# Chunked multi-head retention with gated output and a block-quantized linear layer

A Trainium2 kernel in raw Bass, and a series of changes to it. Each change is traced through the code, then its result is given.

The kernel walks 4096 tokens in eight groups of 512, with four bodies to a group and two head pairs to a body, through the phases START, FIRST, SECOND, MIDDLE and TAIL. START and FIRST also scale the k, v, q and g weights, split them into high and low fp16 parts and store the parts in DRAM, from which later bodies fetch them into `wring`. The tensor engine fills the PSUM banks `mm`, `tp`, `sc` and `ao` with projections, transposes, retention scores and output products, while the scalar and vector engines evacuate and normalize them and GpSimd gates and adds biases. The sync engine issues the DMAs, including the transposing ones. All order between the engines comes from explicit semaphores; for most of those named in `PER`, `at` computes the target counts from the phase, the body and the use.

## The inputs

The reference program's inputs, by name, type and shape:

~~~text
L0_attn_x: float32 [4, 1024, 1024]
L0_attn_Wq: float32 [1024, 1024]
L0_attn_bq: float32 [1024]
L0_attn_Wk: float32 [1024, 1024]
L0_attn_bk: float32 [1024]
L0_attn_Wv: float32 [1024, 1024]
L0_attn_bv: float32 [1024]
L0_attn_Wg: float32 [1024, 1024]
L0_attn_bg: float32 [1024]
L0_attn_Wo: float32 [1024, 1024]
L0_attn_bo: float32 [1024]
L0_attn_gn_w: float32 [1024]
L0_attn_gn_b: float32 [1024]
L0_attn_decay: float32 [16]
L0_ffn_weight: float32 [1024, 1024]
L0_ffn_bias: float32 [1024]
L0_ffn_x_tensor_scale: float32 []
~~~

## The kernel

This version passes the check below. Parts that the changes do not touch are left out, as marked.

~~~python
from contextlib import ExitStack
import numpy as np
import concourse.bass as bass
from concourse import mybir
F32 = mybir.dt.float32
F16 = mybir.dt.float16
BF16 = mybir.dt.bfloat16
I32 = mybir.dt.int32
ALU = mybir.AluOpType
ACT = mybir.ActivationFunctionType
AX_X = mybir.AxisListType.X
ds = bass.ds
P = 128
BATCH, SEQ, E = 4, 1024, 1024
HEADS = 16
HD = E // HEADS
PAIRS = HEADS // 2
KT = E // P
HK = KT // 2
GROUP = 512
CH = GROUP // P
GROUPS = BATCH * SEQ // GROUP
VW = HD + 1
SUB = 64
SUBS = GROUP // SUB
BLK = 16
NB = GROUP // BLK
EPS = 1e-5
EXP_BITS = 0x7F800000
F8_MAX, F4_MAX = 448.0, 6.0
RSQRT_SEED = 0x5F3759DF
ROOT_BIAS = float(127 << 22)
MATS = ("k", "v", "q", "g")
SLICES = 2 * len(MATS)
BATCHES = PAIRS // 2 + 1
F_TILES = ((0, 1, 2), (3, 4, 5), (6, 7), ())
CONST_WIDTHS = (("ident", P), ("ages", SUB), ("causal", SUB), ("pos", P), ("dec_h", HEADS), ("dec_c", PAIRS),
                ("left", 1), ("ts", 1), ("bias", 4 * PAIRS), ("gnp", 2 * (PAIRS + 1)))
CONSTS = {name: (sum(n for _, n in CONST_WIDTHS[:i]), n) for i, (name, n) in enumerate(CONST_WIDTHS)}
NCONST = sum(n for _, n in CONST_WIDTHS)
START, FIRST, SECOND, MIDDLE, TAIL = range(5)
BODIES = (0, CH, CH, CH * (GROUPS - 2), CH)
PER = {
# ... lines 44 to 62 left out
DMA = {"xq_moved", "xqf_moved", "f_loaded", "x_moved", "x_loaded", "res_loaded", "out_stored", "late_stored", "w_k", "w_v", "w_q", "w_g"}
PRIMED_PE = ("mm0_full", "mm1_full", "attn_full")
PRIMED_ACT = ("mm0_free", "mm1_free", "t0_free", "t1_free", "normed")
PRIMED_DVE = ("probs_ready", "xq_ready", "f_max", "late_ready")
PRIMED_POOL = ("gated", "y_ready", "xlo_ready")
PRIMED_SP = ("out_stored", "late_stored", "xq_moved", "xqf_moved", "x_moved")
PRIMED = PRIMED_PE + PRIMED_ACT + PRIMED_DVE + PRIMED_POOL + PRIMED_SP
def at(name, phase, body, k):
    unit = 16 if name in DMA else 1
    if phase == START:
        return ((name in PRIMED) + k) * unit
    base = PER[name][START] + sum(PER[name][f] * BODIES[f] for f in range(FIRST, phase))
    return body * (PER[name][phase] * unit) + (base + k) * unit
def bank_uses(phase):
    t0 = ("k0", "u0", "v1", "u1", "g1")
    t1 = ("v0", "k1", "g0")
    return {n: (0, i + 1) for i, n in enumerate(t0)} | {n: (1, i + 1) for i, n in enumerate(t1)}
def mm_use(u, n):
    return 2 * u + 1 + n // 2
# ... lines 82 to 93 left out
def build(nc, a):
    with ExitStack() as ctx:
        def sb(name, shape, dt=F32):
            return ctx.enter_context(nc.sbuf_tensor(name, shape, dt))
        def bank(name):
            return ctx.enter_context(nc.psum_tensor(name, [P, GROUP], F32))
# ... lines 100 to 141 left out
        xhl = sb("xhl", [P, 2, E], F16)
        ftile = sb("ftile", [P, E])
        xqf = sb("xqf", [P, E], BF16)
        res = sb("res", [P, E])
        ls = sb("ls", [P, 20])
        qs = sb("qs", [P, 5, 2 * NB])
        EXTRA, FMAX = SLICES * BATCHES, SLICES * BATCHES + 5
# ... lines 149 to 159 left out
        banks = {"mm0": mm[0], "mm1": mm[1], "t0": tp[0], "t1": tp[1]}
        four = ctx.enter_context(nc.psum_tensor("four", [P, 4, GROUP], F32))
        sc = [four[:, 0], four[:, 1]]
        ao = [four[:, 2], four[:, 3]]
        s = {name: ctx.enter_context(nc.semaphore(name)) for name in PER}
        const_in = ctx.enter_context(nc.semaphore("const_in"))
        bias_in = ctx.enter_context(nc.semaphore("bias_in"))
        raw_in = [ctx.enter_context(nc.semaphore(f"raw_in{c}")) for c in range(SLICES)]
        stored = [ctx.enter_context(nc.semaphore(f"stored{c}")) for c in range(SLICES)]
        bounded = ctx.enter_context(nc.semaphore("bounded"))
        summed = ctx.enter_context(nc.semaphore("summed"))
        sums_read = ctx.enter_context(nc.semaphore("sums_read"))
        ones_set = ctx.enter_context(nc.semaphore("ones_set"))
        row_max = ctx.enter_context(nc.semaphore("row_max"))
        row_turned = ctx.enter_context(nc.semaphore("row_turned"))
        f_spread = ctx.enter_context(nc.semaphore("f_spread"))
        f_turned = ctx.enter_context(nc.semaphore("f_turned"))
        scales = ctx.enter_context(nc.semaphore("scales"))
        s["scale_step"] = ctx.enter_context(nc.semaphore("scale_step"))
        hi_done = ctx.enter_context(nc.semaphore("hi_done"))
        lo_done = ctx.enter_context(nc.semaphore("lo_done"))
        masked = ctx.enter_context(nc.semaphore("masked"))
        ages_scaled = ctx.enter_context(nc.semaphore("ages_scaled"))
        tables = ctx.enter_context(nc.semaphore("tables"))
        x_in = [ctx.enter_context(nc.semaphore(f"x_in{j}")) for j in range(CH)]
        bias_sum = ctx.enter_context(nc.semaphore("bias_sum"))
        pe_turn = ctx.enter_context(nc.semaphore("pe_turn"))
        v_ones = ctx.enter_context(nc.semaphore("v_ones"))
        raw = wf[:].rearrange("p a b -> p (a b)").bitcast(F32), yT[:, 1].rearrange("p a b c -> p (a b c)").bitcast(F32)
        raw = [raw[c // 4][:, c % 4 * E:(c % 4 + 1) * E] for c in range(SLICES)]
        def halves(b, c):
            if b == 0 and c < 4:
                return wring[:, c].rearrange("p b k x -> p b (k x)")
            return wo[:, :, c, :]
        NEXTRA = FMAX - EXTRA
        spread = gate[:].rearrange("p a b -> p (a b)")[:, 0:NEXTRA * P]
        turned = four[:, 0:2].rearrange("p b x -> p (b x)")[:, 0:NEXTRA * P]
        f_max_turned = ao[0][:, CH * VW:CH * VW + P]
        slice_sums = ao[0][:, GROUP - SLICES:GROUP]
        xs = [xt[:], probs[:].rearrange("p a b c -> p (a b c)"), ftile[:], qT[:].rearrange("p a b -> p (a b)")]
        x_banks = [four[:, 2], four[:, 3], four[:, 0], four[:, 1], tp[0], tp[1], mm[0], mm[1]]
        late_res = probs[:].rearrange("p a b c -> p (a b c)")
        def increment(bk, k):
            c = k // 2
            if k % 2 == 0:
                return tp[bk][:, c * VW:(c + 1) * VW]
            first = CH * SUB + c % 2 * VW
            return sc[c // 2][:, first:first + VW]
        block = ctx.enter_context(nc.Block())
        def waiter(eng, phase, body):
            return lambda name, k: eng.wait_ge(s[name], at(name, phase, body, k))
        @block.sync
        def _(sp):
            for name in PRIMED_SP:
                sp.sem_inc(s[name], 16)
            def load_raw(b, c):
                if b:
                    sp.wait_ge(lo_done, SLICES * (b - 1) + c + 1)
                src = a["w_o"][c * P:(c + 1) * P, :] if b == BATCHES - 1 else a["w_" + MATS[c % 4]][2 * b + c // 4]
                sp.dma_start(raw[c], src).then_inc(raw_in[c], 16)
            def store_parts(b, c):
                sp.wait_ge(lo_done, SLICES * b + c + 1)
                for r in (0, PAIRS) if b == 0 and c < 4 else (2 * b + c // 4,):
                    sp.dma_start(a["parts"][c % 4, r].rearrange("p (b x) -> p b x", b=2), halves(b, c))\
                      .then_inc(stored[c], 16)
            def wait_stored(n, r):
                b, u = (0, 0) if r == PAIRS else (r // 2, r % 2)
                sp.wait_ge(stored[4 * u + n], 16 * (b + 1 if u else b + 2))
            sp.dma_start(consts[:], a["consts"]).then_inc(const_in, 16)
            for t in range(CH):
                sp.dma_start(xs[t], a["x"][t * P:(t + 1) * P, :]).then_inc(x_in[t], 16)
            for c in range(SLICES):
                load_raw(0, c)
            for dst, name in ((out_bias[:], "bo"), (res[:], "bf")):
                sp.dma_start(dst, a[name]).then_inc(bias_in, 16)
            def body(phase, i, parity, q, group):
                w = waiter(sp, phase, i)
                rows = ds(group * GROUP - GROUP + q * P, P) if phase != FIRST else None
                def load_x(ahead):
                    first = group * GROUP + GROUP + q * P + ahead * P
                    sp.dma_start(xt[:], a["x"][ds(first, P), :]).then_inc(s["x_loaded"], 16)
                def load_f(j):
                    sp.dma_start(ftile[:], a["w_f"][ds(q * (2 * P) + j * P, P), :]).then_inc(s["f_loaded"], 16)
                def load_f_raw(t):
                    if t:
                        sp.wait_ge(s["f_max"], at("f_max", START, 0, t))
                    sp.dma_start(ftile[:], a["w_f"][t * P:(t + 1) * P, :]).then_inc(s["f_loaded"], 16)
                def move_x_parts():
                    w("xlo_ready", 1)
                    for j in range(2):
                        sp.dma_start(xnT[:, 1 - parity, j, :, ds(q * P, P)], xhl[:, j, :], transpose=True)\
                          .then_inc(s["x_moved"], 16)
                def move_x():
                    sp.dma_start(xqT[:, 1 - parity, ds(q, 1)].rearrange("p a k t -> p (a k) t"), xq[:],
                                 transpose=True).then_inc(s["xq_moved"], 16)
                def move_f(j):
                    w("xqf_ready", j + 1)
                    sp.dma_start(wf[:, :, ds(q * (2 * P) + j * P, P)], xqf[:], transpose=True)\
                      .then_inc(s["xqf_moved"], 16)
                def load_slice(u, n):
                    w(f"mm{n % 2}_full", mm_use(u, n))
                    if (phase, i, u) == (FIRST, 0, 0):
                        sp.wait_ge(stored[n], 32)
                        sp.wait_ge(lo_done, 4 + n + 1)
                        src, dst = wo[:, :, 4 + n, :], wring[:, n].rearrange("p b k x -> p b (k x)")
                    else:
                        if phase == FIRST:
                            wait_stored(n, q * 2 + u + 1)
                        src = a["parts"][n, ds(q * 2 + u + 1, 1)].rearrange("a p n -> p (a n)")
                        dst = wring[:, n].rearrange("p a b c -> p (a b c)")
                    sp.dma_start(dst, src).then_inc(s["w_" + MATS[n]], 16)
                if phase == TAIL:
                    w("attn_full", 0)
                    w("res_biased", 0)
                    sp.dma_start(late_res, a["x"][rows, :]).then_inc(s["res_loaded"], 16)
                    w("late_stored", 0)
                    sp.wait_ge(s["x_loaded"], at("x_loaded", TAIL, 0, 0))
                    sp.dma_start(xt[:], a["out"][ds(q * P, P), :]).then_inc(s["x_loaded"], 16)
                    w("late_ready", 1)
                    sp.dma_start(a["out"][ds(q * P, P), :], xt[:]).then_inc(s["late_stored"], 16)
                    w("out_ready", 1)
                    sp.dma_start(a["out"][rows, :], res[:]).then_inc(s["out_stored"], 16)
                    return
                if phase == FIRST:
                    f_tiles = iter(F_TILES[i])
                    def next_f():
                        for f in f_tiles:
                            load_f_raw(f)
                            break
                    def pass_on(slices):
                        for c in slices:
                            if i + 1 < BATCHES - 1:
                                store_parts(i + 1, c)
                            if i + 2 < BATCHES:
                                load_raw(i + 2, c)
                    for n in range(2):
# ... lines 296 to 311 left out
                    move_x()
                    load_x(1)
                    if i == 0:
                        pass_on(range(0, 4))
                    load_slice(1, 0)
                    load_slice(1, 1)
                    next_f()
                    pass_on(range(4, SLICES))
                    load_slice(1, 2)
                    next_f()
                    load_slice(1, 3)
                    return
                w("out_stored", 0)
                sp.dma_start(res[:], a["x"][rows, :]).then_inc(s["res_loaded"], 16)
                if phase == SECOND:
                    w("f_max", 0)
                    load_f(0)
                    load_slice(0, 0)
                    load_slice(0, 1)
                    move_x_parts()
                    load_slice(0, 2)
                    w("xq_ready", 1)
                    load_x(1)
                    load_slice(0, 3)
                    load_slice(1, 0)
                    load_slice(1, 1)
                    move_f(0)
                    load_f(1)
                    load_slice(1, 2)
                    load_slice(1, 3)
                    move_x()
                    w("out_ready", 1)
                    sp.dma_start(a["out"][rows, :], res[:]).then_inc(s["out_stored"], 16)
                    move_f(1)
                    return
# ... lines 347 to 353 left out
                w("out_ready", 1)
                sp.dma_start(a["out"][rows, :], res[:]).then_inc(s["out_stored"], 16)
                move_x()
            sp.wait_ge(s["xT_full"], at("xT_full", START, 0, 2))
            sp.dma_start(xt[:], a["x"][GROUP:GROUP + P, :]).then_inc(s["x_loaded"], 16)
            for c in range(4):
                load_raw(1, c)
                store_parts(0, c)
            for phase in (FIRST, SECOND, MIDDLE, TAIL):
                run_phase(sp, phase, body)
            for name in ("out_stored", "late_stored", "w_k", "w_v", "w_q", "w_g"):
                sp.wait_ge(s[name], at(name, TAIL, CH, 0))
            sp.wait_ge(s["x_loaded"], at("x_loaded", TAIL, CH, 0))
        @block.gpsimd
        def _(pool):
# ... lines 369 to 379 left out
            pool.wait_ge(bias_in, 16 * 2)
            nc.gpsimd.tensor_tensor(out_bias[:], out_bias[:], res[:], ALU.add).then_inc(bias_sum, 1)
            def body(phase, i, parity, q, group):
                w = waiter(pool, phase, i)
                def split(n, full, parts):
                    w("mm0_free", n)
                    nc.gpsimd.tensor_tensor(parts[:, 1], full, parts[:, 0], ALU.subtract)\
                      .then_inc(s["kq_split"], 1)
                def decay_q(u):
                    w("kq_split", 2 * u + 2)
                    factor = qfac[:, ds(q * 2 + u, 1), :].broadcast_to([P, CH, P])
                    nc.gpsimd.tensor_tensor(qT[:, u].rearrange("p (c t) -> p c t", c=CH),
                                            qT[:, u].rearrange("p (c t) -> p c t", c=CH), factor,
                                            ALU.mult).then_inc(s["qdec_ready"], 1)
                def gate_y(u):
                    bk, use = bank_uses(phase)[f"g{u}"]
                    w(f"t{bk}_free", use)
                    w("mm1_free", mm_use(u, 3))
                    hi, lo = (yT[:, parity, j, ds(q * 2 + u, 1), :].rearrange("p a t -> p (a t)") for j in range(2))
                    nc.gpsimd.tensor_tensor(hi, gn[:], gate[:, u], ALU.mult)
                    nc.gpsimd.tensor_tensor(gate[:, u], gn[:], gate[:, u], ALU.mult).then_inc(s["gated"], 1)
                    w("gated", u + 1)
                    nc.gpsimd.tensor_tensor(lo, gate[:, u], hi, ALU.subtract).then_inc(s["y_ready"], 1)
                def x_lo():
                    w("xhi_ready", 1)
                    nc.gpsimd.tensor_tensor(xhl[:, 1], xt[:], xhl[:, 0], ALU.subtract).then_inc(s["xlo_ready"], 1)
                def add_biases():
                    w("res_loaded", 1)
                    if phase == TAIL:
                        w("out_stored", 0)
                    nc.gpsimd.tensor_tensor(res[:], late_res if phase == TAIL else res[:], out_bias[:],
                                            ALU.add).then_inc(s["res_biased"], 1)
                if phase == TAIL:
# ... lines 413 to 423 left out
                gate_y(0)
                if phase == SECOND:
                    add_biases()
                gate_y(1)
            for phase in (FIRST, SECOND, MIDDLE, TAIL):
                run_phase(pool, phase, body)
        @block.scalar
        def _(act):
            for name in PRIMED_ACT:
                act.sem_inc(s[name], 1)
            act.wait_ge(const_in, 16)
            nc.scalar.activation(kfac[:], dec_h, ACT.Exp, scale=left)
            nc.scalar.activation(lam[:], dec_c, ACT.Exp, scale=float(SUB))
            act.wait_ge(ages_scaled, 1)
            nc.scalar.activation(dmask[:], dmask[:], ACT.Exp)
            nc.scalar.activation(qfac[:], qfac[:], ACT.Exp).then_inc(tables, 1)
            def copy_x_hi(t, j):
                w("xT_full", 2 * t + j + 1)
                nc.scalar.activation(xnT[:, 0, 0, j * HK:(j + 1) * HK, t * P:(t + 1) * P],
                                     x_banks[2 * t + j][:].rearrange("p (k t) -> p k t", k=HK),
                                     ACT.Copy).then_inc(s["xhi_ready"], 1)
            def square(b, slices):
                for c in slices:
                    act.wait_ge(raw_in[c], 16 * (b + 1))
                    if b:
                        act.wait_ge(stored[c], 16 * (b if c >= 4 else b + 1))
                    if b == 1 and c >= 4:
                        act.wait_ge(s["w_" + MATS[c - 4]], 16)
                    at_slice = SLICES * b + c
                    nc.scalar.activation(halves(b, c)[:, 0].bitcast(BF16), raw[c], ACT.Square,
                                         accum_out=maxs[:, at_slice:at_slice + 1]).then_inc(bounded, 1)
            def scale_of(b, c):
                return o_up[:, c:c + 1] if b == BATCHES - 1 else up[:, b, c // 4, c % 4:c % 4 + 1]
            def split_hi(b, slices):
                act.wait_ge(scales, b + 2 if b else slices[0] // 4 + 1)
                for c in slices:
                    nc.scalar.activation(halves(b, c)[:, 0], raw[c], ACT.Copy, scale=scale_of(b, c)).then_inc(hi_done, 1)
            w = waiter(act, START, 0)
            square(0, range(0, 4))
            for t in range(CH):
                for j in range(2):
                    copy_x_hi(t, j)
            split_hi(0, range(0, 4))
            square(0, range(4, SLICES))
            split_hi(0, range(4, SLICES))
            def body(phase, i, parity, q, group):
                w = waiter(act, phase, i)
                uses = bank_uses(phase)
                def pair(u):
                    return ds(q * 2 + u, 1)
                def evacuate(u, n):
# ... lines 475 to 477 left out
                    if n == 3:
                        w("y_ready", 0)
                    if n == 0 and u == 1:
                        w("scores_full", 1)
                    if n % 2 == 0:
# ... lines 483 to 487 left out
                def x_hi():
                    w("x_moved", 0)
                    w("xn_ready", 1)
                    nc.scalar.activation(xhl[:, 0], xt[:], ACT.Copy).then_inc(s["xhi_ready"], 1)
                def decay_k(u):
                    bk, use = uses[f"k{u}"]
                    w(f"t{bk}_full", use)
                    for h in range(2):
                        last = nc.scalar.activation(
                            kn[:, :, h, :], tp[bk][:].rearrange("p (c h d) -> p c h d", c=CH, h=2)[:, :, h, :],
                            ACT.Copy, scale=kfac[:, ds(q * 4 + 2 * u + h, 1)])
                    last.then_inc(s[f"t{bk}_free"], 1)
                def copy_v(u):
                    bk, use = uses[f"v{u}"]
                    w(f"t{bk}_full", use)
                    nc.scalar.activation(v1[:, :, :, 0:HD], tp[bk][:].rearrange("p (c h d) -> p c h d", c=CH, h=2),
                                         ACT.Copy).then_inc(s[f"t{bk}_free"], 1)
# ... lines 505 to 513 left out
                def affine(u, back=0):
                    bk, use = bank_uses(phase)[f"g{u}"]
                    w(f"t{bk}_full", use - 5 * back)
                    w("gated", u - 2 * back)
                    at_pair = ds(q * 2 + 1 + u - 2 * back, 1)
                    nc.scalar.activation(gn[:], tp[bk][:],
                                         ACT.Identity, bias=gnp[:, 1, at_pair], scale=gnp[:, 0, at_pair])\
                      .then_inc(s[f"t{bk}_free"], 1)
# ... lines 522 to 588 left out
        def _(dve):
# ... lines 590 to 592 left out
            def then(ins):
                here["n"] += 1
                if here["phase"] is None:
                    ins.then_inc(s["scale_step"], 1)
                    dve.wait_ge(s["scale_step"], here["n"])
                else:
                    ins.then_inc(s["step"], 1)
                    dve.wait_ge(s["step"], at("step", here["phase"], here["body"], here["n"]))
            def enter(phase, body):
                here.update(phase=phase, body=body, n=0)
            V = nc.vector
            def rsqrt(y, v, t):
                then(V.tensor_scalar(t.bitcast(I32), v.bitcast(I32), 1, None, ALU.logical_shift_right))
                then(V.tensor_scalar(y.bitcast(I32), t.bitcast(I32), -1.0, float(RSQRT_SEED), ALU.mult, ALU.add))
                for _ in range(3):
                    then(V.tensor_tensor(t, y, y, ALU.mult))
                    then(V.scalar_tensor_tensor(t, t, -0.5, v, ALU.mult, ALU.mult))
                    then(V.scalar_tensor_tensor(y, t, 1.5, y, ALU.add, ALU.mult))
# ... lines 611 to 632 left out
            def half(tile, h):
                return tile[:, h * GROUP:(h + 1) * GROUP]
# ... lines 635 to 648 left out
            def x_lo(t, j):
                w("xhi_ready", 2 * t + j + 1)
                parts = (xnT[:, 0, i, j * HK:(j + 1) * HK, t * P:(t + 1) * P] for i in range(2))
                hi, lo = parts
                V.tensor_tensor(lo, x_banks[2 * t + j][:].rearrange("p (k t) -> p k t", k=HK), hi, ALU.subtract)\
                 .then_inc(s["xnT_ready"], 1)
            def in_scales(work_of):
                saved = dict(here)
                here.update(phase=None, n=saved["scale_n"])
                work_of()
                n = here["n"]
                here.update(saved)
                here["scale_n"] = n
            def roots(z, sums, number):
                dve.wait_ge(summed, number)
                V.tensor_scalar(z.bitcast(I32), sums.bitcast(I32), 1, None, ALU.logical_shift_right)\
                 .then_inc(sums_read, 1)
                dve.wait_ge(sums_read, number)
                then(V.tensor_scalar(z.bitcast(I32), z.bitcast(I32), 1.0, ROOT_BIAS, ALU.mult, ALU.add))
            def powers(z, low, high):
                then(V.tensor_scalar(z.bitcast(I32), z.bitcast(I32), EXP_BITS, None, ALU.bitwise_and))
                then(V.tensor_scalar(z, z, 2.0 ** -50, 2.0 ** 60, ALU.max, ALU.min))
                then(V.tensor_scalar(low, z, 2.0 ** -13, None, ALU.mult))
                then(V.reciprocal(high, low))
# ... lines 673 to 702 left out
            def output_scales(number):
                z, low, high = (o_found[:, j, :] for j in range(3))
                y_low = back[:, 0:BATCHES - 1].rearrange("p b u x -> p (b u) x")[:, :, 6]
                roots(z, slice_sums, number)
                powers(z, low, high)
                then(V.tensor_tensor(z, low, y_low, ALU.mult))
                then(V.tensor_reduce(out_scale, z, AX_X, ALU.max))
                then(V.reciprocal(z[:, 0:1], out_scale))
                V.tensor_scalar(high, y_low, z[:, 0:1], None, ALU.mult).then_inc(scales, 1)
            def split_lo(b, slices):
                for c in slices:
                    dve.wait_ge(hi_done, SLICES * b + c + 1)
                    scale = o_up[:, c:c + 1] if b == BATCHES - 1 else up[:, b, c // 4, c % 4:c % 4 + 1]
                    part = halves(b, c)
                    V.scalar_tensor_tensor(part[:, 1], raw[c], scale, part[:, 0], ALU.mult, ALU.subtract)\
                     .then_inc(lo_done, 1)
            stats = gst[:].rearrange("p a b -> p (a b)")
            mv = ls[:, 0:2 * CH].rearrange("p (t x) -> p t x", x=2)
            var, y, t4 = (ls[:, 8 + 4 * j:12 + 4 * j] for j in range(3))
            dve.wait_ge(const_in, 16)
            for j, src in enumerate((gnp[:, 0, :], gnp[:, 1, :], bias[:, 3, :], bias[:, 0, :], bias[:, 2, :])):
                last = V.tensor_reduce(maxs[:, EXTRA + j:EXTRA + j + 1], src, AX_X, ALU.max,
                                       apply_absolute_value=True)
            then(last)
            V.tensor_copy(spread.rearrange("p (j x) -> p j x", x=P),
                          maxs[:, EXTRA:FMAX].unsqueeze(2).broadcast_to([P, NEXTRA, P])).then_inc(row_max, 1)
            V.memset(ones[:], 1.0).then_inc(ones_set, 1)
            V.memset(state[:], 0.0)
            then(V.memset(v1[:], 1.0))
            then(V.tensor_scalar(x_r6, x_ts, F4_MAX, None, ALU.mult))
            then(V.reciprocal(x_r6, x_r6))
            for t in range(CH):
                dve.wait_ge(x_in[t], 16)
                for h in range(2):
                    last = V.bn_stats(stats[:, 12 * t + 6 * h:12 * t + 6 * h + 6], xs[t][:, h * GROUP:(h + 1) * GROUP])
# ... lines 738 to 741 left out
            then(last)
            dve.wait_ge(row_turned, 1)
            then(V.tensor_reduce(alls[:, EXTRA:FMAX], turned.rearrange("p (j x) -> p j x", x=P), AX_X, ALU.max))
            then(V.tensor_scalar(var, mv[:, :, 1:2].rearrange("p t x -> p (t x)"), EPS, None, ALU.add))
            rsqrt(y, var, t4)
            for t in range(CH):
                V.tensor_scalar(xs[t], xs[t], mv[:, t, 0:1], y[:, t:t + 1], ALU.subtract, ALU.mult)\
                 .then_inc(s["xn_ready"], 1)
            w = waiter(dve, START, 0)
            then(V.tensor_scalar(y_gain, extra_max(0), HD ** 0.5, extra_max(1), ALU.mult, ALU.add))
            then(V.tensor_scalar(y_least, extra_max(2), 1.0, y_gain, ALU.add, ALU.mult))
            then(V.tensor_scalar(y_gain, y_gain, E ** 0.5, None, ALU.mult))
            dve.wait_ge(tables, 1)
            then(V.tensor_scalar(kfac[:], kfac[:], HD ** -0.5, None, ALU.mult))
            for t in range(CH):
                for j in range(2):
                    x_lo(t, j)
                if t == 1:
                    dve.wait_ge(masked, 1)
                    in_scales(lambda: slice_scales(0, slice(0, 1), 1))
            split_lo(0, range(0, 4))
            in_scales(lambda: slice_scales(0, slice(1, 2), 2))
            split_lo(0, range(4, SLICES))
            dve.wait_ge(bias_sum, 1)
            assert here["n"] == PER["step"][START], ("start", here["n"])
            def spread_f_max():
                in_scales(lambda: then(V.tensor_reduce(w_ts, maxs[:, FMAX:FMAX + KT], AX_X, ALU.max)))
                V.tensor_copy(f_row[:], w_ts.broadcast_to([P, P])).then_inc(f_spread, 1)
            def weight_scales():
                dve.wait_ge(f_turned, 1)
                dve.wait_ge(summed, BATCHES + 1)
                then(V.tensor_reduce(w_ts, f_max_turned, AX_X, ALU.max))
                then(V.tensor_scalar(w_ts, w_ts, 1.0 / (F8_MAX * F4_MAX), None, ALU.mult))
                then(V.tensor_scalar(w_r6, w_ts, F4_MAX, None, ALU.mult))
                then(V.tensor_tensor(ffn_scale, w_ts, x_ts, ALU.mult))
                then(V.reciprocal(w_r6, w_r6))
            def body(phase, i, parity, q, group):
                w = waiter(dve, phase, i)
                enter(phase, i)
                uses = bank_uses(phase)
                if phase == TAIL:
                    w("x_loaded", 1)
                    w("late_full", 2)
                    for h in range(2):
                        V.scalar_tensor_tensor(half(xt, h), sc[h], ffn_scale, half(xt, h), ALU.mult, ALU.add)\
                         .then_inc(s["late_added"], 1)
# ... lines 788 to 842 left out
                def find_f_max():
                    for f in f_tiles:
                        dve.wait_ge(s["f_loaded"], at("f_loaded", START, 0, f + 1))
                        V.tensor_reduce(maxs[:, FMAX + f:FMAX + f + 1], ftile[:], AX_X, ALU.max,
                                        apply_absolute_value=True).then_inc(s["f_max"], 1)
                        break
                def scale_batch():
                    if i + 1 < BATCHES - 1:
                        in_scales(lambda: slice_scales(i + 1, slice(0, 2), i + 3))
                    else:
                        in_scales(lambda: output_scales(i + 3))
                def f_half(h):
                    quantize_half(ftile, h, xqf, "xqf_ready")
                def f_scales(j):
                    w("f_loaded", j + 1)
                    quantize_scales(ftile, w_ts, w_r6)
                    w("xqf_moved", j)
# ... lines 860 to 933 left out
            def emit_half(w, h, bank, use):
                o = half(res, h)
                if h == 0:
                    w("res_biased", 1)
                w(f"{bank}_full", use)
                V.scalar_tensor_tensor(o, banks[bank][:], out_scale, o, ALU.mult, ALU.add)\
                 .then_inc(s[f"{bank}_free"], 1)
            def emit_linear(w, h, bank, use, after="mm0", after_use=None):
                o = half(res, h)
                w(f"{after}_free", use if after_use is None else after_use)
                w(f"{bank}_full", use)
                V.scalar_tensor_tensor(o, banks[bank][:], ffn_scale, o, ALU.mult, ALU.add)\
                 .then_inc(s[f"{bank}_free"], 1)
            def emit_done(w, name, use):
                w(name, use)
                V.tensor_copy(ls[:, 19:20], ls[:, 15:16]).then_inc(s["out_ready"], 1)
            run_phase(dve, FIRST, body)
            for phase in (SECOND, MIDDLE, TAIL):
                run_phase(dve, phase, body)
        @block.tensor
        def _(pe):
            for name in PRIMED_PE:
                pe.sem_inc(s[name], 1)
            MM = nc.tensor.matmul
            def sum_slices(b, first, count):
                pe.wait_ge(bounded, SLICES * b + first + count)
                at_batch = slice(SLICES * b + first, SLICES * b + first + count)
                MM(slice_sums[:, first:first + count], ones[:], maxs[:, at_batch], start=True, stop=True)\
                    .then_inc(summed, 1)
            pe.wait_ge(const_in, 16)
            w = waiter(pe, START, 0)
            pe.wait_ge(row_max, 1)
            for j in range(NEXTRA):
                last = nc.tensor.transpose(turned[:, j * P:(j + 1) * P], spread[:, j * P:(j + 1) * P], ident)
            last.then_inc(row_turned, 1)
            for t in range(CH):
                w("xn_ready", t + 1)
                for j in range(2):
                    for k in range(HK):
                        last = nc.tensor.transpose(x_banks[2 * t + j][:, k * P:(k + 1) * P],
                                                   xs[t][:, (j * HK + k) * P:(j * HK + k + 1) * P], ident)
                    last.then_inc(s["xT_full"], 1)
            pe.wait_ge(ones_set, 1)
            pe.wait_ge(s["xnT_ready"], 1)
            sum_slices(0, 0, 4)
            pe.wait_ge(sums_read, 1)
            sum_slices(0, 4, 4)
            def finish_half(w, parity, q, h, bank, use):
                w(f"{bank}_free", use - 1)
                out = banks[bank]
                y = yT[:, 1 - parity]
                n = 0
                for k in range(KT):
                    for yj, wj in ((0, 0), (0, 1), (1, 0)):
                        last = MM(out[:], y[:, yj, k, ds(q * P, P)],
                                  wo[:, wj, k, h * GROUP:(h + 1) * GROUP], start=(n == 0), stop=(n == 3 * KT - 1))
                        n += 1
                last.then_inc(s[f"{bank}_full"], 1)
            def linear(out, parity, q, h):
                xs = xqT[:, 1 - parity, ds(q, 1)].rearrange("p a k t -> p (a k) t")
                for k in range(KT):
                    last = MM(out, xs[:, k, :], wf[:, k, h * GROUP:(h + 1) * GROUP],
                              start=(k == 0), stop=(k == KT - 1))
                return last
            def finish_linear(w, parity, q, h, bank, use):
                w(f"{bank}_free", use - 1)
                pe.wait_ge(s["xqf_moved"], at("xqf_moved", MIDDLE, 0, 0))
                linear(banks[bank][:], parity, q, h).then_inc(s[f"{bank}_full"], 1)
            def body(phase, i, parity, q, group, last_g=True):
                w = waiter(pe, phase, i)
                if phase == FIRST:
                    last_g = i > 0
                uses = bank_uses(phase)
                def transpose_g(u, back=0):
                    bk, use = uses[f"g{u}"]
                    w("normed", u + 1 - 2 * back)
                    w(f"t{bk}_free", use - 1 - 5 * back)
                    for c in range(CH):
                        last = nc.tensor.transpose(tp[bk][:, c * P:(c + 1) * P], work[:, c * P:(c + 1) * P], ident)
                    last.then_inc(s[f"t{bk}_full"], 1)
                if phase == TAIL:
                    pe.wait_ge(s["xq_moved"], i * 16 + at("xq_moved", TAIL, 0, 1 - CH))
                    w("late_ready", 0)
                    linear(sc[0], 1 - parity, q, 0).then_inc(s["late_full"], 1)
# ... lines 1018 to 1021 left out
                    finish_linear(w, parity, q, 1, "t1", 1)
                    pe.wait_ge(s["y_ready"], at("y_ready", TAIL, 0, 0))
                    finish_half(w, parity, q, 0, "mm0", 1)
                    finish_half(w, parity, q, 1, "t0", 1)
                    return
                def project(u, n):
                    use = mm_use(u, n)
                    if (phase, i, u) == (FIRST, 0, 0):
                        pe.wait_ge(lo_done, n + 1)
                    else:
                        w("w_" + MATS[n], u)
                    w(f"mm{n % 2}_free", use - 1)
                    j = 0
                    for k in range(KT):
                        for wj, xj in ((0, 0), (0, 1), (1, 0)):
                            last = MM(mm[n % 2][:], wring[:, n, wj, k, :], xnT[:, parity, xj, k, :],
                                      start=(j == 0), stop=(j == 3 * KT - 1))
                            j += 1
                    last.then_inc(s[f"mm{n % 2}_full"], 1)
                def transpose_kv(u, which, src, evacuated):
                    bk, use = uses[f"{which}{u}"]
                    w(f"mm{evacuated}_free", mm_use(u, evacuated))
                    w(f"t{bk}_free", use - 1)
                    for c in range(CH):
                        last = nc.tensor.transpose(tp[bk][:, c * P:(c + 1) * P], src[:, c * P:(c + 1) * P], ident)
                    last.then_inc(s[f"t{bk}_full"], 1)
# ... lines 1048 to 1060 left out
                def state_increments(u):
# ... lines 1062 to 1066 left out
                    w("probs_ready", u + 1)
                    pe.sem_inc(pe_turn, 1)
                    for k in range(SUBS):
                        rows, c = slice(k % 2 * SUB, (k % 2 + 1) * SUB), k // 2
# ... lines 1071 to 1076 left out
                def attend_within(u):
                    w("normed", u)
                    pe.sem_inc(pe_turn, 1)
                    for k in range(SUBS):
                        for h in range(2):
                            last = MM(ao[h][tokens(k), columns(k)], probs[tokens(k), h, k // 2, 0:SUB],
                                      v1[tokens(k), k // 2, h, :], start=(k < 2), stop=False, skip_group_check=True)
                    last.then_inc(s["within"], 1)
                def attend_earlier(u):
                    w("qdec_ready", u + 1)
                    b, n = uses[f"u{u}"]
                    w(f"t{b}_free", n)
                    w("within", u + 1)
                    pe.sem_inc(pe_turn, 1)
                    for k in range(1 if parity == 0 else 0, SUBS):
                        for h in range(2):
                            r = slice(h * HD, (h + 1) * HD)
                            last = MM(ao[h][tokens(k), columns(k)], qT[r, u, k * SUB:(k + 1) * SUB], state[r, k],
                                      start=False, stop=True, skip_group_check=True)
                    last.then_inc(s["attn_full"], 1)
                pe.wait_ge(s["xnT_ready"], 2 * CH)
                pe.wait_ge(s["x_moved"], group * (CH * 2 * 16) + 16)
                project(0, 0)
                project(0, 1)
                if phase == FIRST and i:
                    w("normed", 0)
                    if i == CH - 1:
                        pe.wait_ge(f_spread, 1)
                        nc.tensor.transpose(f_max_turned, f_row[:], ident).then_inc(f_turned, 1)
                    sum_slices(i + 1, 0, SLICES)
                if last_g:
                    transpose_g(1, 1)
                project(0, 2)
                transpose_kv(0, "v", vT, 1)
                transpose_kv(0, "k", kT, 0)
                project(0, 3)
                project(1, 0)
                if phase == FIRST and i == 0:
                    pe.wait_ge(sums_read, 2)
                    sum_slices(1, 0, SLICES)
                scores(0)
                project(1, 1)
                state_increments(0)
                if phase == FIRST:
                    pe.wait_ge(sums_read, i + 3)
                attend_within(0)
                transpose_kv(1, "k", kT, 0)
# ... lines 1124 to 1127 left out
                scores(1)
                if phase == FIRST:
                    transpose_g(0)
                    state_increments(1)
                    attend_within(1)
                    attend_earlier(1)
                    return
                pe.wait_ge(s["y_ready"], group * (2 * CH) + 1)
                finish_half(w, parity, q, 0, "mm0", 5)
                transpose_g(0)
# ... lines 1138 to 1147 left out
            run_phase(pe, FIRST, body)
            pe.wait_ge(lo_done, SLICES * BATCHES)
            run_phase(pe, SECOND, body)
            run_phase(pe, MIDDLE, body)
            for i in range(BODIES[TAIL]):
                body(TAIL, i, 0, i, GROUPS, last_g=(i == 0))
def kernel(**inputs):
# ... lines 1155 to 1158 left out
    def pair_slices(w):
        return np.ascontiguousarray(w.reshape(KT, P, PAIRS, P).transpose(2, 1, 0, 3)).reshape(PAIRS, P, E)
    def feature_columns(*vs):
        return np.ascontiguousarray(np.stack([v.reshape(PAIRS, P).T for v in vs], 1))
# ... lines 1163 to 1191 left out
    for name, v in arrays.items():
        fed["in_" + name] = v
        a[name] = nc.dram_tensor("in_" + name, v.shape, mybir.dt.from_np(v.dtype), kind="ExternalInput").ap()
    a["parts"] = nc.dram_tensor("parts", (4, PAIRS + 1, P, 2 * KT * P), F16, kind="Internal").ap()
    a["out"] = nc.dram_tensor("out", (BATCH * SEQ, E), F32, kind="ExternalOutput").ap()
# ... lines 1197 to 1200 left out
~~~

## The check

Each version is built for the chip and then run in the instruction-level simulator with its race detector on. The run must end, and the outputs must be finite and agree with the reference within bounds. A version can fail by a data race (a PSUM bank conflict among them), a semaphore race, a deadlock, NaN or inf, wrong values, a read of memory that it has not written, or a refusal by the build. The simulator fills memory that was never written with NaN and refuses most reads of bytes that still belong to an earlier tile.

## Change 1, to the kernel above

~~~diff
--- before.py
+++ after.py
@@ -968,16 +968,15 @@
             last.then_inc(row_turned, 1)
             for t in range(CH):
                 w("xn_ready", t + 1)
+                if t == 2:
+                    pe.wait_ge(ones_set, 1)
+                    pe.wait_ge(s["xnT_ready"], 1)
+                    sum_slices(0, 0, 4)
                 for j in range(2):
                     for k in range(HK):
                         last = nc.tensor.transpose(x_banks[2 * t + j][:, k * P:(k + 1) * P],
                                                    xs[t][:, (j * HK + k) * P:(j * HK + k + 1) * P], ident)
                     last.then_inc(s["xT_full"], 1)
-            pe.wait_ge(ones_set, 1)
-            pe.wait_ge(s["xnT_ready"], 1)
-            sum_slices(0, 0, 4)
-            pe.wait_ge(sums_read, 1)
-            sum_slices(0, 4, 4)
             def finish_half(w, parity, q, h, bank, use):
                 w(f"{bank}_free", use - 1)
                 out = banks[bank]
@@ -1097,6 +1096,9 @@
                 pe.wait_ge(s["xnT_ready"], 2 * CH)
                 pe.wait_ge(s["x_moved"], group * (CH * 2 * 16) + 16)
                 project(0, 0)
+                if phase == FIRST and i == 0:
+                    pe.wait_ge(sums_read, 1)
+                    sum_slices(0, 4, 4)
                 project(0, 1)
                 if phase == FIRST and i:
                     w("normed", 0)
~~~

The change issues `sum_slices(0, 0, 4)` before the transposes of `t == 2`, and `sum_slices(0, 4, 4)` after `project(0, 0)` of the first FIRST body. Two things are to be checked: whether `copy_x_hi` and `x_lo` have finished with `x_banks[0]` before `slice_sums` is written there, and whether every wait ahead of the second sum can be met without `summed` reaching 2.

`x_banks[0]` is `four[:, 2]`, the bank of `ao[0]` and so of `slice_sums`. Its readers are `copy_x_hi(0, 0)`, which raises `xhi_ready` to 1, and `x_lo(0, 0)`, which waits for that 1 and on completion raises `xnT_ready` to 1. The moved code keeps `pe.wait_ge(s["xnT_ready"], 1)`, so both are done. The `t == 0` transposes they need are already issued, and `bounded` reaches 4 from squares that precede `copy_x_hi` on the scalar engine. Later transposes go to `tp` and `mm`.

Ahead of the second sum stand `xnT_ready` at 8, `x_moved` at its prime of 16, and `project(0, 0)`, which asks `lo_done` for 1 and `mm0_free` for its prime. After `x_lo(1, 1)` the vector engine calls `slice_scales(0, slice(0, 1), 1)`, whose sum number is 1. `split_lo(0, range(0, 4))` precedes the call numbered 2, and its `hi_done` comes from a `split_hi` that asks `scales` for only 1.

`sums_read` at 1 follows the first sum, and `bounded` at 8 follows that `split_hi`. None of them needs `summed` at 2, so the circle never closes.

Verdict: it passes the check.

Result: the version passed the check.

## Change 2, to the kernel above

~~~diff
--- before.py
+++ after.py
@@ -324,7 +324,6 @@
                 w("out_stored", 0)
                 sp.dma_start(res[:], a["x"][rows, :]).then_inc(s["res_loaded"], 16)
                 if phase == SECOND:
-                    w("f_max", 0)
                     load_f(0)
                     load_slice(0, 0)
                     load_slice(0, 1)
@@ -765,6 +764,7 @@
             dve.wait_ge(bias_sum, 1)
             assert here["n"] == PER["step"][START], ("start", here["n"])
             def spread_f_max():
+                dve.wait_ge(s["f_max"], at("f_max", SECOND, 0, 0))
                 in_scales(lambda: then(V.tensor_reduce(w_ts, maxs[:, FMAX:FMAX + KT], AX_X, ALU.max)))
                 V.tensor_copy(f_row[:], w_ts.broadcast_to([P, P])).then_inc(f_spread, 1)
             def weight_scales():
~~~

The change removes the sync engine's `f_max` wait ahead of `load_f(0)` in SECOND and adds a wait on `f_max` at the head of `spread_f_max`. Two things are to be checked: whether `load_f(0)` still follows the last `find_f_max` read of `ftile`, and whether all `f_max` increments that `spread_f_max` awaits come from instructions issued before it on the vector engine.

`find_f_max` reads `ftile` and raises `f_max` once per tile, for the eight tiles in `F_TILES`. `spread_f_max` now waits for all of them before its copy raises `f_spread`. In FIRST with `i == CH - 1` the tensor engine stops at `pe.wait_ge(f_spread, 1)`, which precedes `project(0, 2)` and `project(1, 0)`.

In that same body the sync engine's `load_slice(1, 0)` waits for `mm0_full` at `mm_use(1, 0)`, which is 3: `project(0, 0)`, `project(0, 2)`, `project(1, 0)`. `load_f(0)` of SECOND comes later in the sync engine's program, and the DMA page of the Trainium skill puts semaphore waits on the issuing sequencer, before dispatch. The load therefore follows the last `find_f_max` read.

`at("f_max", SECOND, 0, 0)` sums the START and FIRST increments: one prime and eight reductions, nine, all made by the vector engine. `F_TILES` hands out three, three, two and no tiles, so the last belong to body 2. The reduce over `maxs[:, FMAX:FMAX + KT]` takes all eight columns as input, so its place is behind all eight, and the wait asks for nothing later.

Verdict: it passes the check.

Result: the version passed the check.

## Change 3, to the kernel above

~~~diff
--- before.py
+++ after.py
@@ -447,8 +447,6 @@
                     act.wait_ge(raw_in[c], 16 * (b + 1))
                     if b:
                         act.wait_ge(stored[c], 16 * (b if c >= 4 else b + 1))
-                    if b == 1 and c >= 4:
-                        act.wait_ge(s["w_" + MATS[c - 4]], 16)
                     at_slice = SLICES * b + c
                     nc.scalar.activation(halves(b, c)[:, 0].bitcast(BF16), raw[c], ACT.Square,
                                          accum_out=maxs[:, at_slice:at_slice + 1]).then_inc(bounded, 1)
~~~

The change removes from `square` the wait on the `w_k`, `w_v`, `w_q` and `w_g` semaphores for `b == 1` and `c >= 4`. Two things are to be checked: whether the first `load_slice` copies out of `wo[:, :, 4 + n, :]` have finished before `square` writes `halves(1, c)`, and whether the `stored[c]` wait covers the `store_parts` read of the same bytes.

`halves(1, c)` returns `wo[:, :, c, :]`, and with `c = 4 + n` these are the bytes that `load_slice(0, n)` of the first FIRST body copies into `wring[:, n]`. That DMA signals only `"w_" + MATS[n]`; for `n == 3` it is `w_g`, and the slice is `wo[:, :, 7, :]`. `square` for `b == 1`, `c == 7` is left with `raw_in[7]` at 32 and `stored[7]` at 16, and neither counts this copy.

The tensor engine gives no indirect order. `sum_slices(1, 0, SLICES)` needs `bounded` at 16, hence all eight squares of batch 1, and it precedes `scores(0)` and `project(1, 1)`. The consumer that waits for the copied `g` slice, `project(1, 3)`, comes later still. The square may overwrite the high half while the DMA reads it.

`stored[7]` at 16 is reached by the single DMA of `store_parts(0, 7)`, which reads the same bytes, so that read is covered. The DMA page of the Trainium skill gives completion semaphores as the author's ordering; this one belongs to a different transfer. The race is on `wo`.

Verdict: it fails with a data race.

Result: the version failed with a data race.

~~~text
RaceCondition: Single-core race (core 0)
WRITE(wo) without proper synchronization with prior op READ(wo) that updates w_g to 16, but this WRITE only waited on w_g >= 0. The prior op is SDMA packets on HWDGE queue of SP (qSPDynamicHW) engines 0,1,2,3,4,5,6,7,8,9,10,11,12,13,14,15 (#42 on engine 0).
Prior Instruction I-129 :  SP DMACopy wait:S[lo_done]>=8 out=[dt.float16@wring_set+6144:[[8192, 128], [1024, 2], [1, 1024]]] in=[dt.float16@wo_set+7168:[[16384, 128], [8192, 2], [1, 1024]]] queue=qSPDynamicHW mode=Copy oob_is_err=True cce_op=AluOpType.bypass single_packet=False ant_dge_precooked=False  update:S[w_g]+=16
[cut]
~~~

## Change 4, on top of change 1

~~~diff
--- before.py
+++ after.py
@@ -324,7 +324,6 @@
                 w("out_stored", 0)
                 sp.dma_start(res[:], a["x"][rows, :]).then_inc(s["res_loaded"], 16)
                 if phase == SECOND:
-                    w("f_max", 0)
                     load_f(0)
                     load_slice(0, 0)
                     load_slice(0, 1)
@@ -765,6 +764,7 @@
             dve.wait_ge(bias_sum, 1)
             assert here["n"] == PER["step"][START], ("start", here["n"])
             def spread_f_max():
+                dve.wait_ge(s["f_max"], at("f_max", SECOND, 0, 0))
                 in_scales(lambda: then(V.tensor_reduce(w_ts, maxs[:, FMAX:FMAX + KT], AX_X, ALU.max)))
                 V.tensor_copy(f_row[:], w_ts.broadcast_to([P, P])).then_inc(f_spread, 1)
             def weight_scales():
~~~

The change deletes `w("f_max", 0)` before `load_f(0)` in SECOND and makes `spread_f_max` begin with a wait for `at("f_max", SECOND, 0, 0)`. Two things are to be checked: whether the vector engine reaches that count from work issued ahead of `spread_f_max`, and whether the sync engine's remaining waits hold `load_f(0)` until `find_f_max` has last read `ftile`.

`f_max` is raised only on the vector engine: one prime, then one increment for each `find_f_max` reduce. `F_TILES` gives bodies 0 to 3 of FIRST three, three, two and no tiles, so `at("f_max", SECOND, 0, 0)`, which counts START and FIRST, is nine. `spread_f_max` reduces the eight columns `maxs[:, FMAX:FMAX + KT]` that those calls write, so it belongs behind all eight. Their loads wait on nothing that `f_spread` releases, because the tensor engine asks for it only in body 3.

For `load_f(0)`, start from `pe.wait_ge(f_spread, 1)` in body 3. Inside the FIRST bodies, the version it starts from added a sum only under `i == 0`, so here `project(0, 2)` and `project(1, 0)` still follow that wait. `load_slice(1, 0)` on the sync engine needs `mm0_full` at `mm_use(1, 0) == 3`, the completion of `project(1, 0)`.

`load_f(0)` of SECOND is issued after that wait. The chain runs from the nine counts of `f_max` through `f_spread` and `mm0_full` to the load, so the last read of `ftile` is over when the DMA overwrites it.

Verdict: it passes the check.

Result: the version passed the check.
